# A change to a kernel

A Trainium2 kernel in raw Bass. Each change is traced through the code before it is run; then its result is given, and at the end why.

## The inputs

The reference program's inputs, by name, type and shape:

~~~text
L0_attn_x: float32 [4, 512, 128]
L0_attn_qkv_w: float32 [384, 128]
L0_attn_qkv_b: float32 [384]
L0_attn_proj_w: float32 [128, 128]
L0_attn_proj_b: float32 [128]
L0_ffn_w_gate: int32 [384, 128]
L0_ffn_w_up: int32 [384, 128]
L0_ffn_w_down: int32 [128, 384]
L1_attn_Wq: float32 [128, 128]
L1_attn_bq: float32 [128]
L1_attn_Wk: float32 [128, 128]
L1_attn_bk: float32 [128]
L1_attn_Wv: float32 [128, 128]
L1_attn_bv: float32 [128]
L1_attn_Wo: float32 [128, 128]
L1_attn_bo: float32 [128]
L1_attn_src_blocks: int32 [3]
L1_attn_tgt_blocks: int32 [3]
L1_ffn_gate_w: float32 [8, 128]
L1_ffn_gate_proj_w: float32 [8, 256, 128]
L1_ffn_up_proj_w: float32 [8, 256, 128]
L1_ffn_down_proj_w: float32 [8, 128, 256]
~~~

## The kernel

This version passes the check below. Parts that the changes do not touch are left out, as marked.

~~~python
from contextlib import ExitStack
import concourse.bass as bass
from concourse import mybir
F32 = mybir.dt.float32
BF16 = mybir.dt.bfloat16
I32 = mybir.dt.int32
ALU = mybir.AluOpType
ACT = mybir.ActivationFunctionType
AX_X = mybir.AxisListType.X
P = 128
EPS = 1e-5
MASKED = -1e30
def build(nc, x, wq, wk, wv, bq, bk, bv, wo, bo, wg_T, wu_T, wd_T, src_blocks, tgt_blocks, router_T, eg_T, eu_T,
          ed_T, out):
    B, S, D = x.shape
    H, HD = 16, 8
    NT = S // P
    U = 2 * B
    HID = wg_T.shape[1]
    HB = HID // P
    E, EH = eg_T.shape[1], eg_T.shape[2]
    EB = EH // P
    T = B * S
    CAP = int(1.25 * T / E)
    NB = S // 64
    QSCALE = HD ** -0.5
    NSRC = src_blocks.shape[0]
    PLACES = 2 * CAP
    JE = PLACES // P
    N_PLACES = E * PLACES
    ROW = D + 2
    HALF = PLACES // 2
    PROD_ROWS, MASK_ROW, M_ROW, ROWS = 48, 48, 56, 59
    SLOTS = (((0, 3, 1), (2, 5, 1)), ((3, 6, 2), (1, 6, 4)), ((4, 5, 1), (0, 1, 1)))
    z_dram = [[nc.dram_tensor(f"z{i}_{side}", (6, P, S), BF16, kind="Internal").ap() for side in range(2)]
              for i in range(2)]
    x_places = nc.dram_tensor("x_places", (N_PLACES + 2 * T, ROW), F32, kind="Internal").ap()
    y_tokens = nc.dram_tensor("y_tokens", (2 * T + N_PLACES, D), F32, kind="Internal").ap()
    with ExitStack() as ctx:
        def sb(name, shape, dt=F32):
            return ctx.enter_context(nc.sbuf_tensor(name, shape, dt))
        def sem(name):
            return ctx.enter_context(nc.semaphore(name))
        ident = sb("ident", [P, P])
# ... lines 45 to 47 left out
        zero_rows = sb("zero_rows", [NB, S], BF16)
        key_rows = sb("key_rows", [NB + 3, S], BF16)
# ... lines 50 to 81 left out
        part = [sb(f"part{i}", [P, 2, S], BF16) for i in range(3)]
        qk_f = sb("qk_f", [P, 2, S])
        QO = [sb(f"QO{i}", [P, H // 2, S], BF16) for i in range(3)]
        KO = [sb(f"KO{i}", [P, H // 2, S], BF16) for i in range(3)]
        Vp = [sb(f"Vp{i}", [P, NT, H, 32]) for i in range(2)]
        PT = sb("PT", [P, 4, 2, S])
# ... lines 88 to 96 left out
        h_all = sb("h_all", [P, 2 * EB * PLACES])
        h0_T = h_all[:, 0:HB * S].rearrange("p (i t) -> p i t", t=S)
        h1_T = h_all[:].rearrange("p (n i t) -> p n i t", n=2, i=EB)
        places = [sb(f"places{i}", [P, JE, D]) for i in range(2)]
        meta = sb("meta", [P, E, JE, 2])
        places_T = [sb(f"places_T{i}", [P, PLACES]) for i in range(2)]
        y_sb = [sb(f"y_sb{i}", [P, JE, D]) for i in range(2)]
        zero_f = sb("zero_f", [P, ROW])
        empty = sb("empty", [P, E * JE, 2])
        warm = sb("warm", [P, NT])
        neg_one = sb("neg_one", [P, NT])
        before = sb("before", [P, E, E], BF16)
# ... lines 109 to 128 left out
        ps = ctx.enter_context(nc.psum_tensor("ps", [P, 8, 512], F32))
        def ps_bf(bank):
            return ps[:, bank, :].bitcast(BF16)
        PV_BANK, SIDE = 6, 7
        first_loaded = sem("first_loaded")
        proj_loaded = sem("proj_loaded")
        ffn_loaded = sem("ffn_loaded")
        emptied = sem("emptied")
        empty_ready = sem("empty_ready")
        loaded = sem("loaded")
        x_loaded = [sem(f"x_loaded{b}") for b in range(B)]
        zeros = sem("zeros")
        consts = sem("consts")
        rows_set = sem("rows_set")
        cleared = sem("cleared")
        warmed = sem("warmed")
        first_ready = sem("first_ready")
        ready = sem("ready")
        pool_setup = sem("pool_setup")
# ... lines 148 to 158 left out
        xnT_ready = sem("xnT_ready")
        qk_ps = sem("qk_ps")
        qk_f_ready = sem("qk_f_ready")
        rest_ready = sem("rest_ready")
        part_ready = sem("part_ready")
        z_written = sem("z_written")
        first_rows = sem("first_rows")
        qk_rows = [sem(f"qk_rows{i}") for i in range(3)]
        v_ps = sem("v_ps")
        v_read = sem("v_read")
# ... lines 169 to 196 left out
        places_in = [sem(f"places_in{i}") for i in range(2)]
        places_ps = sem("places_ps")
        places_ready = sem("places_ready")
# ... lines 200 to 212 left out
        place_ready = sem("place_ready")
        route_links = sem("route_links")
        SLOTS_U = 16
        Z_WRITES, M_DMAS = 6, 2
        PAIRS_U, LEAD = 32, 24
        N_PAIRS = PAIRS_U * U
        EXPERTS_FROM = 4
        def layer(u):
            return u // B
        def seq(u):
            return u % B
# ... lines 224 to 229 left out
        def reads_of(u):
            return 16 * sum(4 if layer(v) == 0 else 32 for v in range(u % 3, u + 1, 3))
# ... lines 232 to 261 left out
        def pair_of(kind, n):
            return turn[kind, n] % 3
        def take_pair(pe, kind, n):
# ... lines 265 to 270 left out
            return i % 3
        def across(pair, a, z):
            return ps[:, 2 * pair:2 * pair + 2, :].rearrange("p k n -> p (k n)")[:, a:z]
        def empty_places(sp):
            sp.wait_ge(empty_ready, 2)
            dst = x_places[0:N_PLACES].rearrange("(e p j) d -> p e j d", p=P, j=JE)
            for e in range(E):
                sp.dma_start(dst[:, e, :, 0:D], zero_f[:, 0:D].unsqueeze(1).to_broadcast([P, JE, D])).then_inc(emptied, 16)
                sp.dma_start(dst[:, e, :, D:ROW], empty[:, e * JE:(e + 1) * JE, :]).then_inc(emptied, 16)
            for k in range(2):
                sp.dma_start(y_tokens[k * T:(k + 1) * T].rearrange("(p n) d -> p n d", p=P),
                             zero_f[:, 0:D].unsqueeze(1).to_broadcast([P, T // P, D])).then_inc(emptied, 16)
        N_EMPTIED = 16 * (2 * E + 2)
        def load_places(sp, e):
            if e == 0:
                sp.wait_ge(scattered, 16 * 2 * NT * B)
            if e >= 2:
                sp.wait_ge(places_ps, e - 1)
            src = x_places[e * PLACES:(e + 1) * PLACES].rearrange("(p j) d -> p j d", j=JE)
            sp.dma_start(places[e % 2][:], src[:, :, 0:D]).then_inc(places_in[e % 2], 16)
        def load_meta(sp):
            src = x_places[0:N_PLACES].rearrange("(e p j) d -> p e j d", p=P, j=JE)
            for e in range(E):
                sp.dma_start(meta[:, e], src[:, e, :, D:ROW]).then_inc(meta_in, 16)
        def results_of(pair):
            t = (Vp[0][:].rearrange("p k h f -> p (k h f)"), h_all[:])[pair]
# ... lines 297 to 312 left out
        def operand_writes(sp, p, side):
            if p >= 2 and side == 0:
                sp.wait_ge(qk_rows[(p - 2) % 3], reads_of(p - 2))
                if p == 2:
                    sp.wait_ge(first_rows, 16 * 4)
            for i in range(3):
                sp.wait_ge(part_ready, 6 * p + 3 * side + i + 1)
                a, z, step = SLOTS[i][side]
                dst = z_dram[p % 2][side].rearrange("s m t -> m s t")[:, a:z:step, :]
                n = len(range(a, z, step))
                sp.dma_start(dst, part[i][:, side, :].unsqueeze(1).to_broadcast([P, n, S])).then_inc(z_written, 16)
        def operand_reads_0(sp, p):
            sp.wait_ge(z_written, 16 * Z_WRITES * (p + 1))
            if p >= 3:
                sp.wait_ge(exp_done, 32 * (p - 2))
            src = [z_dram[p % 2][side].rearrange("s (d h) t -> (s d) h t", h=H) for side in range(2)]
            if p == 0:
                for a, landed in ((0, first_rows), (4, qk_rows[0])):
                    for half in range(2):
                        for side, t in ((0, QO), (1, KO)):
                            sp.dma_start(t[0][64 * half:64 * half + PROD_ROWS, a:a + 4],
                                         src[side][:, 8 * half + a:8 * half + a + 4, :]).then_inc(landed, 16)
            else:
                for half in range(2):
                    for side, t in ((0, QO), (1, KO)):
                        sp.dma_start(t[p % 3][64 * half:64 * half + PROD_ROWS],
                                     src[side][:, 8 * half:8 * half + 8, :]).then_inc(qk_rows[p % 3], 16)
        def operand_reads_1(sp, p, half):
            if half == 0:
                sp.wait_ge(z_written, 16 * Z_WRITES * (p + 1))
                sp.wait_ge(exp_done, 32 * (p - 2))
            for j in range(8):
                for side, t in ((0, QO), (1, KO)):
                    rows = t[p % 3][64 * half:64 * half + PROD_ROWS, j, :]
                    src = z_dram[p % 2][side].rearrange("s (d c) (h t) -> h (s d) c t", c=H, t=32)[8 * half + j]
                    sp.dma_start(rows.rearrange("p (c t) -> p c t", c=H), src).then_inc(qk_rows[p % 3], 16)
            if p < B + 3:
                sp.wait_ge(mask_ready, 1)
                dst = QO[p % 3][64 * half + MASK_ROW:64 * half + MASK_ROW + NB]
                src = mask_q[:].rearrange("p c b t -> p (c b t)").unsqueeze(1).to_broadcast([NB, 8, S])
                sp.dma_start(dst, src).then_inc(mask_rows, 16)
        def max_rows(sp, u, a):
            sp.wait_ge(mT_ready, 2 * u + a + 1)
            for half in range(2):
                row = 64 * half + M_ROW
                sp.dma_start(QO[u % 3][row:row + 3, 4 * a:4 * a + 4, :],
                             mT[12 * half:12 * half + 12, a, :]).then_inc(m_rows[a], 16)
        def sync_unit(sp, u):
# ... lines 361 to 381 left out
                load_places(sp, 7)
            if p < U and layer(p) == 1:
                operand_reads_1(sp, p, 1)
            if u == 0:
                empty_places(sp)
        def deviation(pool, p):
            pool.wait_ge(mv_ready, p + 1)
            pool.tensor_tensor(var_eps[:], mv[:, :, 1], eps_t[:], ALU.add).then_inc(rstd_ready, 1)
            pool.wait_ge(rstd_ready, 2 * p + 1)
            if p >= 1:
                pool.wait_ge(xn_ready, p)
            pool.tensor_tensor(rstd[:], var_eps[:], neg_half[:], ALU.pow).then_inc(rstd_ready, 1)
        def normalize(eng, p):
            eng.wait_ge(rstd_ready, 2 * p + 2)
            if p >= 2:
                eng.wait_ge(xnT_ps, p - 1)
            if p >= B + 2:
                eng.wait_ge(scattered, 16 * 2 * NT * (p - 1 - B))
            for t in range(NT):
                last = eng.tensor_scalar(xe[p % 2][:, t, 0, 0:D], xs[p][:, t, :], mv[:, t, 0:1], rstd[:, t:t + 1],
                                         ALU.subtract, ALU.mult)
            last.then_inc(xn_ready, 1)
# ... lines 404 to 417 left out
        def send_results(pool, e):
            if e == 0:
                pool.wait_ge(meta_in, 16 * E)
            pool.wait_ge(y_copied, e + 1)
            for j in range(JE):
                pool.wait_ge(exp_done, 2 * result_slot(e) + 2 + j)
                pool.indirect_dma_start(out=y_tokens[:], out_offset=bass.IndirectOffsetOnAxis(
                    ap=meta[:].bitcast(I32)[:, e, j, 0:1], axis=0), in_=y_sb[e % 2][:, j, :],
                    in_offset=None).then_inc(y_sent[e % 2], 16)
        def parts(eng, p, side):
            base, k = 6 * p + 3 * side, 2 * p + side
            f = qk_f[:, side, :]
            eng.wait_ge(qk_f_ready, k + 1)
            if p >= 1:
                eng.wait_ge(z_written, 16 * Z_WRITES * p)
            eng.tensor_copy(part[0][:, side, :], f).then_inc(part_ready, 1)
            eng.wait_ge(part_ready, base + 1)
            eng.tensor_tensor(f, f, part[0][:, side, :], ALU.subtract).then_inc(rest_ready, 1)
            eng.wait_ge(rest_ready, k + 1)
            eng.tensor_copy(part[1][:, side, :], f).then_inc(part_ready, 1)
            eng.wait_ge(part_ready, base + 2)
            eng.tensor_tensor(part[2][:, side, :], f, part[1][:, side, :], ALU.subtract).then_inc(part_ready, 1)
        def split_max(pool, u, a):
            bt = 2 * u + a
            m, r = (v[:, a].rearrange("p t (h j) -> p t h j", h=2) for v in (mx, mr))
            q = mp[:, a]
            pool.wait_ge(max_read, PAIRS_U // 2 * (bt + 1))
            if bt >= 2:
                pool.wait_ge(mT_ps, bt - 1)
            pool.tensor_copy(q[:, :, :, 0, :], m).then_inc(m_chain, 1)
            pool.wait_ge(m_chain, 3 * bt + 1)
            pool.tensor_tensor(r, m, q[:, :, :, 0, :], ALU.subtract).then_inc(m_chain, 1)
            pool.wait_ge(m_chain, 3 * bt + 2)
            pool.tensor_copy(q[:, :, :, 1, :], r).then_inc(m_chain, 1)
            pool.wait_ge(m_chain, 3 * bt + 3)
            pool.tensor_tensor(q[:, :, :, 2, :], r, q[:, :, :, 1, :], ALU.subtract).then_inc(m_split, 1)
        def residual_base(pool, u):
            L = layer(u)
# ... lines 456 to 527 left out
        def pool_unit(pool, u, route, masks):
# ... lines 529 to 532 left out
            if spread:
                scatter(pool, n, (0, 1), u, 0)
            split_max(pool, u, 1)
            if u == 0:
                dequantize(pool)
                empty_setup_pool(pool)
            if u == 1:
                pool.wait_ge(loaded, N_LOAD)
                pool.wait_ge(consts, N_CONST)
                scale_q(pool, 1).then_inc(ready, 1)
                mask_table(pool, masks)
            if p < U:
                parts(pool, p, 0)
                if spread:
# ... lines 547 to 564 left out
                split_max(pool, n, 0)
            if u == U - 2:
                send_results(pool, 1)
            if f < U and layer(f) == 1:
                choose_experts(pool, f, route)
            if p == U - 1:
                scatter(pool, p, (1, 2, 3), u, 12)
# ... lines 572 to 576 left out
        def qk_mm(pe, p, side, bank):
            pe.wait_ge(xnT_ready, p + 1)
            w = (w_q, w_k)[side][layer(p)]
            pe.matmul(ps[:, bank, :], w[:], xnT[p % 4][:], start=True, stop=True).then_inc(qk_ps, 1)
# ... lines 581 to 592 left out
        def value_bias(pe):
            pe.wait_ge(proj_loaded, 16 * 3)
            pe.matmul(ps[:, PV_BANK, 0:D], b_v0[:].to_broadcast([P, P]), w_proj[0][:], start=True, stop=True).then_inc(
                v_bias_ps, 1)
        def max_mms(pe, q):
            u, m = q // PAIRS_U, q % PAIRS_U
            s, qt, jj = m // 8, m % 8 // 2, m % 2
            if m == 0:
                if u == 0:
                    pe.wait_ge(first_rows, 16 * 4)
                else:
                    pe.wait_ge(qk_rows[u % 3], reads_of(u))
                if B <= u < B + 3:
                    pe.wait_ge(mask_rows, 32 * (u - B + 1))
            if q == PAIRS_U // 2:
                pe.wait_ge(qk_rows[0], reads_of(0))
            pair = take_pair(pe, "max", q)
            rows = PROD_ROWS if layer(u) == 0 else M_ROW
            for half in range(2):
                mm = pe.matmul(ps[:, 2 * pair + half, :], rows_of(QO[u % 3], half, 2 * s + jj, rows, (qt, qt + 1)),
                               rows_of(KO[u % 3], half, 2 * s + jj, rows, (0, NT)), start=True, stop=True)
            mm.then_inc(max_ps, 1)
        def max_transposes(pe, u, a):
            pe.wait_ge(m_split, 2 * u + a + 1)
            for t in range(NT):
                last = pe.transpose(ps_bf(SIDE)[0:24, t * P:(t + 1) * P],
                                    mp[:, a, t].rearrange("p h i j -> p (h i j)"), ident_bf[:])
            last.then_inc(mT_ps, 1)
# ... lines 621 to 682 left out
        def out_mms(pe, u, tiles):
            L = layer(u)
# ... lines 685 to 760 left out
                        pe.wait_ge(lg_ready, seq(f) + 1)
                max_transposes(pe, n, 0)
        def tensor_unit(pe, u):
            pe.wait_ge(m_rows[0], 16 * M_DMAS * (u + 1))
            for slot in range(SLOTS_U):
                if slot == 8:
                    pe.wait_ge(m_rows[1], 16 * M_DMAS * (u + 1))
                maxima = pairs_at(u, slot)
                score_mms(pe, u, slot, 0)
# ... lines 770 to 797 left out
        def xnT_copy(act, p, bank):
            act.wait_ge(xnT_ps, p + 1)
            act.copy(xnT[p % 4][:], ps[:, bank, :]).then_inc(xnT_ready, 1)
        def qk_copy(act, p, side, bank):
            act.wait_ge(qk_ps, 2 * p + side + 1)
            if p >= 1:
                act.wait_ge(part_ready, 6 * (p - 1) + 3 * side + 3)
            act.activation(qk_f[:, side, :], ps[:, bank, :], ACT.Identity,
                           bias=(b_q, b_k)[side][layer(p)][:]).then_inc(qk_f_ready, 1)
        def maxima_copy(act, u, a):
            act.wait_ge(mT_ps, 2 * u + a + 1)
            if u >= 1:
                act.wait_ge(m_rows[a], 16 * M_DMAS * u)
            act.copy(mT[:, a, :], ps_bf(SIDE)[0:24, 0:S]).then_inc(mT_ready, 1)
        def exponential(act, e):
            act.wait_ge(st_ps, e + 1)
# ... lines 814 to 822 left out
        def half_tanh(act, L, g):
# ... lines 824 to 827 left out
            elif L == 1:
                act.wait_ge(h_ready[0], HB * B)
            act.activation(th[:, g % 2, 0:n], ps[:, 2 * pair_of(f"gate{L}", g), 0:n], ACT.Tanh, scale=0.5).then_inc(
                tanh_done[L], 1)
        def places_copy(act, e):
            act.wait_ge(places_ps, e + 1)
            if e >= 2:
                act.wait_ge(up_ps[1], 4 * (e - 1))
            act.copy(places_T[e % 2][:], across(pair_of("places", e), 0, PLACES)).then_inc(places_ready, 1)
        def result_copy(act, e):
            act.wait_ge(expert_ps, e + 1)
            if e == 0:
                act.wait_ge(meta_in, 16 * E)
            if e >= 2:
                act.wait_ge(y_sent[e % 2], 16 * JE * (e // 2))
            for j in range(JE):
                last = act.activation(y_sb[e % 2][:, j, :], across(pair_of("expert", e), j * P, (j + 1) * P),
# ... lines 845 to 903 left out
        def statistics(dve, p):
            if p < B:
                dve.wait_ge(x_loaded[p], 16)
            else:
                dve.wait_ge(unit_done, p - B + 1)
            for t in range(NT):
                last = dve.bn_stats(stats[:, t, :], xs[p][:, t, :])
            last.then_inc(stats_done, 1)
            dve.wait_ge(stats_done, p + 1)
            if p >= 1:
                dve.wait_ge(xn_ready, p)
            for t in range(NT):
                last = dve.bn_aggr(mv[:, t, :], stats[:, t, :])
            last.then_inc(mv_ready, 1)
        def read_v(dve, p, bank):
            dve.wait_ge(v_ps, p + 1)
            if p >= 2:
                dve.wait_ge(pv_done, SLOTS_U * (p - 1))
            if p == 0:
                dve.wait_ge(cleared, N_CLEARED)
            for c in range(2):
                cols = slice(HD * c, HD * c + HD)
                if layer(p) == 0:
# ... lines 927 to 938 left out
        def add_value_bias(dve):
            dve.wait_ge(v_bias_ps, 1)
            dve.tensor_tensor(b_proj[0][:], ps[:, PV_BANK, 0:D], b_proj[0][:], ALU.add).then_inc(v_bias_added, 1)
        def read_max(dve, q):
            u, m = q // PAIRS_U, q % PAIRS_U
            s, qt, jj = m // 8, m % 8 // 2, m % 2
            a = s // 2
            if m % 16 == 0 and u >= 1:
                dve.wait_ge(m_split, 2 * u + a - 1)
            pair = pair_of("max", q)
            col = 2 * (s % 2) + jj
            dve.wait_ge(max_ps, q + 1)
            dve.tensor_reduce(mx[:, a, qt, col:col + 5:4], ps[:, 2 * pair:2 * pair + 2, :], AX_X, ALU.max,
                              negate=True).then_inc(max_read, 1)
# ... lines 953 to 1045 left out
        proj_loads = [(b_v0[:], bv[0][:, None]), (w_proj[0][:], wo[0]),
                      (b_proj[0][:], bo[0][None, :].to_broadcast([P, D]))]
        ffn_loads = [(wg[:].bitcast(I32), wg_T), (wu[:].bitcast(I32), wu_T), (wd[:].bitcast(I32), wd_T.rearrange("(b p) d -> p b d", p=P))]
# ... lines 1049 to 1056 left out
        N_LOAD, N_FIRST = 16 * len(loads), 16 * len(first_loads)
        def load_x(sp, b):
            sp.dma_start(xs[b][:], x[b].rearrange("(t p) d -> p t d", p=P)).then_inc(x_loaded[b], 16)
        def first_setup_pool(pool):
            pool.memset(eps_t[:], EPS).then_inc(zeros, 1)
            pool.memset(neg_half[:], -0.5).then_inc(zeros, 1)
            pool.wait_ge(zeros, 2)
            for n, t in enumerate((ident, ident_bf)):
                pool.memset(t[:], 0.0).then_inc(consts, 1)
                pool.wait_ge(consts, 2 * n + 1)
                pool.affine_select(out=t[:], in_=t[:], compare_op=ALU.not_equal, fill=1.0, base=0,
                                   pattern=[[-1, P]], channel_multiplier=1).then_inc(consts, 1)
        def rows_setup_pool(pool):
            pool.memset(zero_rows[:], 0.0).then_inc(consts, 1)
            pool.memset(key_rows[:], 1.0).then_inc(consts, 1)
            pool.wait_ge(consts, N_IDENT + 2)
            pool.tensor_copy(key_rows[0:NB].rearrange("p (c b t) -> p c b t", c=H, b=NB),
                             ident[0:NB, 0:NB].unsqueeze(1).unsqueeze(3).to_broadcast([NB, H, NB, 4])).then_inc(
                                 consts, 1)
        N_IDENT, N_ROWS, N_CONST, N_CLEARED = 4, 7, 18, 6
        def values_setup_pool(pool):
            for v in Vp:
                pool.memset(v[:], 0.0).then_inc(cleared, 1)
            pool.wait_ge(cleared, 2)
            for v in Vp:
                for c in range(2):
                    pool.memset(v[:].rearrange("p t (ri c j) f -> p c (t ri) j f", c=2, j=2)[
                        :, c, :, :, 16 + c:17 + c], 1.0).then_inc(cleared, 1)
        def setup_pool(pool):
            pool.memset(ones_bf[:], 1.0).then_inc(pool_setup, 1)
            pool.memset(tri[:], 1.0).then_inc(consts, 1)
            pool.wait_ge(consts, N_ROWS + 1)
            pool.affine_select(out=tri[:], in_=tri[:], compare_op=ALU.is_ge, fill=0.0, base=0,
                               pattern=[[1, P]], channel_multiplier=-1).then_inc(consts, 1)
            pool.memset(neg_one[:], -1.0).then_inc(consts, 1)
            pool.memset(carry[:, 0, :], 0.0).then_inc(consts, 1)
            pool.memset(before[:], 1.0).then_inc(consts, 1)
            pool.wait_ge(consts, N_ROWS + 5)
            pool.affine_select(out=before[:], in_=before[:], compare_op=ALU.is_ge, fill=0.0, base=-1,
                               pattern=[[1, E], [-1, E]], channel_multiplier=0).then_inc(consts, 1)
            pool.iota(blk_q[:], pattern=[[1, NB]], base=0, channel_multiplier=0,
                      allow_small_or_imprecise_dtypes=True).then_inc(consts, 1)
            pool.iota(blk_k[:], pattern=[[0, NB]], base=0, channel_multiplier=1,
                      allow_small_or_imprecise_dtypes=True).then_inc(consts, 1)
            pool.iota(place_base[:], pattern=[[0, NT], [CAP, 2], [PLACES, E]], base=-1, channel_multiplier=0,
                      allow_small_or_imprecise_dtypes=True).then_inc(consts, 1)
            pool.iota(dest_0[:], pattern=[[P, NT], [T, 2]], base=0, channel_multiplier=1,
                      allow_small_or_imprecise_dtypes=True).then_inc(consts, 1)
            pool.iota(dump_0[:], pattern=[[P, NT], [T, 2]], base=N_PLACES, channel_multiplier=1,
                      allow_small_or_imprecise_dtypes=True).then_inc(consts, 1)
        def empty_setup_pool(pool):
            pool.memset(zero_f[:], 0.0).then_inc(empty_ready, 1)
            pool.memset(empty[:], 0.0).then_inc(pool_setup, 1)
            pool.wait_ge(pool_setup, 5)
            pool.iota(empty[:].bitcast(I32).rearrange("p (e j) c -> p e j c", j=JE)[:, :, :, 0],
                      pattern=[[PLACES, E], [1, JE]], base=2 * T, channel_multiplier=JE).then_inc(empty_ready, 1)
        def dequantize(pool):
            pool.wait_ge(ffn_loaded, 16 * len(ffn_loads))
            for n_w, f in enumerate((wg, wu, wd)):
                pool.tensor_copy(f[:], f[:].bitcast(I32)).then_inc(pool_setup, 1)
                pool.wait_ge(pool_setup, n_w + 2)
                last = pool.tensor_scalar(f[:], f[:], 1.0 / 127.0, None, ALU.mult)
            last.then_inc(ready, 1)
        def scale_q(eng, L):
            eng.tensor_scalar(w_q[L][:], w_q[L][:], QSCALE, None, ALU.mult)
            return eng.tensor_scalar(b_q[L][:], b_q[L][:], QSCALE, None, ALU.mult)
        def row_constants(sp, i):
            sp.wait_ge(consts, N_ROWS)
            for half in range(2):
                lo = 64 * half + MASK_ROW
                sp.dma_start(QO[i][lo:lo + NB], zero_rows[:].unsqueeze(1).to_broadcast([NB, 8, S])).then_inc(
                    rows_set, 16)
                sp.dma_start(KO[i][lo:lo + NB + 3], key_rows[:].unsqueeze(1).to_broadcast([NB + 3, 8, S])).then_inc(
                    rows_set, 16)
        N_ROW_DMAS = 12
        def mask_table(pool, chain):
            pool.tensor_copy(st_f[:], st_i[:]).then_inc(mask_in, 1)
            pool.wait_ge(mask_in, 1)
# ... lines 1135 to 1154 left out
        def _(sp):
            load_x(sp, 0)
            for dst, src in first_loads:
                sp.dma_start(dst, src).then_inc(first_loaded, 16)
            load_x(sp, 1)
            operand_writes(sp, 0, 0)
            operand_writes(sp, 0, 1)
            operand_reads_0(sp, 0)
            row_constants(sp, 0)
            for dst, src in proj_loads:
                sp.dma_start(dst, src).then_inc(proj_loaded, 16)
            load_x(sp, 2)
            operand_writes(sp, 1, 0)
            operand_writes(sp, 1, 1)
            operand_reads_0(sp, 1)
            row_constants(sp, 1)
            row_constants(sp, 2)
            max_rows(sp, 0, 0)
            for dst, src in ffn_loads:
                sp.dma_start(dst, src).then_inc(ffn_loaded, 16)
            load_x(sp, 3)
            for dst, src in loads:
                sp.dma_start(dst, src).then_inc(loaded, 16)
            for u in range(U):
                sync_unit(sp, u)
            for pair in range(2):
                load_results(sp, pair)
            for b in range(B):
                store(sp, b)
            sp.wait_ge(stored, 16 * B)
        @block.gpsimd
        def _(pool):
            first_setup_pool(pool)
            deviation(pool, 0)
            rows_setup_pool(pool)
            deviation(pool, 1)
            normalize(pool, 1)
            values_setup_pool(pool)
            parts(pool, 1, 0)
            parts(pool, 1, 1)
            deviation(pool, 2)
            normalize(pool, 2)
            split_max(pool, 0, 0)
            setup_pool(pool)
            residual_base(pool, 0)
            route, masks = Chain(pool, route_links), Chain(pool, mask_links)
            for u in range(U):
                pool_unit(pool, u, route, masks)
            for e in range(3, E):
                send_results(pool, e)
        @block.vector
        def _(dve):
            statistics(dve, 0)
            dve.wait_ge(first_loaded, N_FIRST)
            scale_q(dve, 0).then_inc(first_ready, 1)
            normalize(dve, 0)
            statistics(dve, 1)
            parts(dve, 0, 0)
            parts(dve, 0, 1)
            read_v(dve, 0, 5)
            for q in range(10):
                read_max(dve, q)
            statistics(dve, 2)
            for q in range(10, 16):
                read_max(dve, q)
            add_value_bias(dve)
            for q in range(16, LEAD):
                read_max(dve, q)
            for u in range(U):
                vector_unit(dve, u)
            last_vector(dve)
        @block.scalar
        def _(act):
            act.wait_ge(zeros, 1)
            act.activation(warm[:], eps_t[:], ACT.Exp).then_inc(warmed, 1)
            xnT_copy(act, 0, SIDE)
            qk_copy(act, 0, 0, PV_BANK)
            qk_copy(act, 0, 1, 4)
            xnT_copy(act, 1, SIDE)
            qk_copy(act, 1, 0, SIDE)
            qk_copy(act, 1, 1, SIDE)
            maxima_copy(act, 0, 0)
            for u in range(U):
                scalar_unit(act, u)
            last_scalar(act)
        @block.tensor
        def _(pe):
            pe.wait_ge(consts, N_IDENT)
            xnT_mms(pe, 0, SIDE)
            pe.wait_ge(first_ready, 1)
            qk_mm(pe, 0, 0, PV_BANK)
            qk_mm(pe, 0, 1, 4)
            v_mms(pe, 0, 5)
            xnT_mms(pe, 1, SIDE)
            qk_mm(pe, 1, 0, SIDE)
            pe.wait_ge(v_read, 1)
            for q in range(5):
                max_mms(pe, q)
            pe.wait_ge(qk_f_ready, 3)
            qk_mm(pe, 1, 1, SIDE)
            for q in range(5, 10):
                max_mms(pe, q)
            for q in range(10, 16):
                max_mms(pe, q)
            value_bias(pe)
            for q in range(16, 20):
                max_mms(pe, q)
            pe.wait_ge(qk_f_ready, 4)
            max_transposes(pe, 0, 0)
            for q in range(20, LEAD):
                max_mms(pe, q)
            pe.wait_ge(v_bias_added, 1)
            pe.wait_ge(rows_set, 16 * N_ROW_DMAS)
            pe.wait_ge(mT_ready, 1)
            for u in range(U):
                tensor_unit(pe, u)
            last_tensor(pe)
def kernel(L0_attn_x, L0_attn_qkv_w, L0_attn_qkv_b, L0_attn_proj_w, L0_attn_proj_b, L0_ffn_w_gate, L0_ffn_w_up,
# ... lines 1273 to 1289 left out
    arrays = {
# ... lines 1291 to 1296 left out
        "bv": np.stack([heads_grouped(np.tile(qkv_b[None, 256:384], (128, 1)))[:, 0], blocks_last(L1_attn_bv)]),
# ... lines 1298 to 1306 left out
    args = {n: nc.dram_tensor("in_" + n, a.shape, mybir.dt.from_np(a.dtype), kind="ExternalInput").ap()
            for n, a in arrays.items()}
    out = nc.dram_tensor("out_y", arrays["x"].shape, F32, kind="ExternalOutput").ap()
# ... lines 1310 to 1313 left out
~~~

## The check

Each version is built for the chip and then run in the instruction-level simulator with its race detector on. The run must end, and the outputs must be finite and agree with the reference within bounds. A version can fail by a data race, a semaphore race, a deadlock, NaN or inf, wrong values, a read of memory that it has not written, or a refusal by the build. The simulator fills memory that was never written with NaN and refuses most reads of bytes that still belong to an earlier tile.

## Change 1, to the kernel above

~~~diff
--- before.py
+++ after.py
@@ -97,12 +97,14 @@
         h_all = sb("h_all", [P, 2 * EB * PLACES])
         h0_T = h_all[:, 0:HB * S].rearrange("p (i t) -> p i t", t=S)
         h1_T = h_all[:].rearrange("p (n i t) -> p n i t", n=2, i=EB)
-        places = [sb(f"places{i}", [P, JE, D]) for i in range(2)]
+        expert_io = sb("expert_io", [P, 6 * PLACES])
+        places, y_sb = ([expert_io[:, n * PLACES:(n + 1) * PLACES].rearrange("p (j d) -> p j d", d=D)
+                         for n in range(first, first + 2)] for first in (0, 2))
+        places_T = [expert_io[:, n * PLACES:(n + 1) * PLACES] for n in range(4, 6)]
+        N_FILL = E // 2 * JE * ROW
+        fill = expert_io[:, 0:N_FILL]
+        fill_zero = expert_io[:, N_FILL:N_FILL + 8 * D]
         meta = sb("meta", [P, E, JE, 2])
-        places_T = [sb(f"places_T{i}", [P, PLACES]) for i in range(2)]
-        y_sb = [sb(f"y_sb{i}", [P, JE, D]) for i in range(2)]
-        zero_f = sb("zero_f", [P, ROW])
-        empty = sb("empty", [P, E * JE, 2])
         warm = sb("warm", [P, NT])
         neg_one = sb("neg_one", [P, NT])
         before = sb("before", [P, E, E], BF16)
@@ -139,7 +141,8 @@
         x_loaded = [sem(f"x_loaded{b}") for b in range(B)]
         zeros = sem("zeros")
         consts = sem("consts")
-        rows_set = sem("rows_set")
+        rows_made = sem("rows_made")
+        rows_set = [sem(f"rows_set{i}") for i in range(3)]
         cleared = sem("cleared")
         warmed = sem("warmed")
         first_ready = sem("first_ready")
@@ -159,10 +162,10 @@
         xnT_ready = sem("xnT_ready")
         qk_ps = sem("qk_ps")
         qk_f_ready = sem("qk_f_ready")
-        rest_ready = sem("rest_ready")
-        part_ready = sem("part_ready")
-        z_written = sem("z_written")
-        first_rows = sem("first_rows")
+        rest_ready = [sem(f"rest_ready{side}") for side in range(2)]
+        part_ready = [sem(f"part_ready{side}") for side in range(2)]
+        z_written = [sem(f"z_written{side}") for side in range(2)]
+        first_rows = [sem(f"first_rows{i}") for i in range(2)]
         qk_rows = [sem(f"qk_rows{i}") for i in range(3)]
         v_ps = sem("v_ps")
         v_read = sem("v_read")
@@ -213,7 +216,7 @@
         place_ready = sem("place_ready")
         route_links = sem("route_links")
         SLOTS_U = 16
-        Z_WRITES, M_DMAS = 6, 2
+        Z_WRITES, M_DMAS = 3, 2
         PAIRS_U, LEAD = 32, 24
         N_PAIRS = PAIRS_U * U
         EXPERTS_FROM = 4
@@ -271,23 +274,23 @@
             return i % 3
         def across(pair, a, z):
             return ps[:, 2 * pair:2 * pair + 2, :].rearrange("p k n -> p (k n)")[:, a:z]
-        def empty_places(sp):
-            sp.wait_ge(empty_ready, 2)
-            dst = x_places[0:N_PLACES].rearrange("(e p j) d -> p e j d", p=P, j=JE)
-            for e in range(E):
-                sp.dma_start(dst[:, e, :, 0:D], zero_f[:, 0:D].unsqueeze(1).to_broadcast([P, JE, D])).then_inc(emptied, 16)
-                sp.dma_start(dst[:, e, :, D:ROW], empty[:, e * JE:(e + 1) * JE, :]).then_inc(emptied, 16)
-            for k in range(2):
-                sp.dma_start(y_tokens[k * T:(k + 1) * T].rearrange("(p n) d -> p n d", p=P),
-                             zero_f[:, 0:D].unsqueeze(1).to_broadcast([P, T // P, D])).then_inc(emptied, 16)
-        N_EMPTIED = 16 * (2 * E + 2)
+        def empty_places(sp, part):
+            sp.wait_ge(empty_ready, part + 1)
+            if part == 0:
+                for k in range(2):
+                    sp.dma_start(y_tokens[k * T:(k + 1) * T].rearrange("(p m n) d -> p m (n d)", p=P, n=8),
+                                 fill_zero.unsqueeze(1).to_broadcast([P, T // P // 8, 8 * D])).then_inc(emptied, 16)
+            first = part * (E // 2) * PLACES
+            sp.dma_start(x_places[first:first + E // 2 * PLACES].rearrange("(e p j) d -> p e (j d)", p=P, j=JE),
+                         fill.rearrange("p (e n) -> p e n", e=E // 2)).then_inc(emptied, 16)
+        N_EMPTIED = 16 * 4
         def load_places(sp, e):
             if e == 0:
                 sp.wait_ge(scattered, 16 * 2 * NT * B)
             if e >= 2:
                 sp.wait_ge(places_ps, e - 1)
             src = x_places[e * PLACES:(e + 1) * PLACES].rearrange("(p j) d -> p j d", j=JE)
-            sp.dma_start(places[e % 2][:], src[:, :, 0:D]).then_inc(places_in[e % 2], 16)
+            sp.dma_start(places[e % 2], src[:, :, 0:D]).then_inc(places_in[e % 2], 16)
         def load_meta(sp):
             src = x_places[0:N_PLACES].rearrange("(e p j) d -> p e j d", p=P, j=JE)
             for e in range(E):
@@ -314,32 +317,37 @@
             if p >= 2 and side == 0:
                 sp.wait_ge(qk_rows[(p - 2) % 3], reads_of(p - 2))
                 if p == 2:
-                    sp.wait_ge(first_rows, 16 * 4)
+                    for landed in first_rows:
+                        sp.wait_ge(landed, 16 * 4)
             for i in range(3):
-                sp.wait_ge(part_ready, 6 * p + 3 * side + i + 1)
+                sp.wait_ge(part_ready[side], 3 * p + i + 1)
                 a, z, step = SLOTS[i][side]
                 dst = z_dram[p % 2][side].rearrange("s m t -> m s t")[:, a:z:step, :]
                 n = len(range(a, z, step))
-                sp.dma_start(dst, part[i][:, side, :].unsqueeze(1).to_broadcast([P, n, S])).then_inc(z_written, 16)
+                sp.dma_start(dst, part[i][:, side, :].unsqueeze(1).to_broadcast([P, n, S])).then_inc(
+                    z_written[side], 16)
         def operand_reads_0(sp, p):
-            sp.wait_ge(z_written, 16 * Z_WRITES * (p + 1))
             if p >= 3:
                 sp.wait_ge(exp_done, 32 * (p - 2))
-            src = [z_dram[p % 2][side].rearrange("s (d h) t -> (s d) h t", h=H) for side in range(2)]
-            if p == 0:
-                for a, landed in ((0, first_rows), (4, qk_rows[0])):
-                    for half in range(2):
-                        for side, t in ((0, QO), (1, KO)):
-                            sp.dma_start(t[0][64 * half:64 * half + PROD_ROWS, a:a + 4],
-                                         src[side][:, 8 * half + a:8 * half + a + 4, :]).then_inc(landed, 16)
-            else:
+            for half in range(2):
+                for side, t in ((0, QO), (1, KO)):
+                    if half == 0:
+                        sp.wait_ge(z_written[side], 16 * Z_WRITES * (p + 1))
+                    src = z_dram[p % 2][side].rearrange("s (d h) t -> (s d) h t", h=H)
+                    sp.dma_start(t[p % 3][64 * half:64 * half + PROD_ROWS],
+                                 src[:, 8 * half:8 * half + 8, :]).then_inc(qk_rows[p % 3], 16)
+        def first_reads(sp):
+            for side, a, n, landed in ((0, 0, 2, first_rows[0]), (0, 2, 2, first_rows[1]), (1, 0, 2, first_rows[0]),
+                                       (1, 2, 2, first_rows[1]), (0, 4, 4, qk_rows[0]), (1, 4, 4, qk_rows[0])):
+                sp.wait_ge(z_written[side], 16 * Z_WRITES)
+                src = z_dram[0][side].rearrange("s (d h) t -> (s d) h t", h=H)
                 for half in range(2):
-                    for side, t in ((0, QO), (1, KO)):
-                        sp.dma_start(t[p % 3][64 * half:64 * half + PROD_ROWS],
-                                     src[side][:, 8 * half:8 * half + 8, :]).then_inc(qk_rows[p % 3], 16)
+                    sp.dma_start((QO, KO)[side][0][64 * half:64 * half + PROD_ROWS, a:a + n],
+                                 src[:, 8 * half + a:8 * half + a + n, :]).then_inc(landed, 16)
         def operand_reads_1(sp, p, half):
             if half == 0:
-                sp.wait_ge(z_written, 16 * Z_WRITES * (p + 1))
+                for side in range(2):
+                    sp.wait_ge(z_written[side], 16 * Z_WRITES * (p + 1))
                 sp.wait_ge(exp_done, 32 * (p - 2))
             for j in range(8):
                 for side, t in ((0, QO), (1, KO)):
@@ -382,8 +390,8 @@
                 load_places(sp, 7)
             if p < U and layer(p) == 1:
                 operand_reads_1(sp, p, 1)
-            if u == 0:
-                empty_places(sp)
+            if u < 2:
+                empty_places(sp, u)
         def deviation(pool, p):
             pool.wait_ge(mv_ready, p + 1)
             pool.tensor_tensor(var_eps[:], mv[:, :, 1], eps_t[:], ALU.add).then_inc(rstd_ready, 1)
@@ -425,18 +433,18 @@
                     ap=meta[:].bitcast(I32)[:, e, j, 0:1], axis=0), in_=y_sb[e % 2][:, j, :],
                     in_offset=None).then_inc(y_sent[e % 2], 16)
         def parts(eng, p, side):
-            base, k = 6 * p + 3 * side, 2 * p + side
+            base, k = 3 * p, 2 * p + side
             f = qk_f[:, side, :]
             eng.wait_ge(qk_f_ready, k + 1)
             if p >= 1:
-                eng.wait_ge(z_written, 16 * Z_WRITES * p)
-            eng.tensor_copy(part[0][:, side, :], f).then_inc(part_ready, 1)
-            eng.wait_ge(part_ready, base + 1)
-            eng.tensor_tensor(f, f, part[0][:, side, :], ALU.subtract).then_inc(rest_ready, 1)
-            eng.wait_ge(rest_ready, k + 1)
-            eng.tensor_copy(part[1][:, side, :], f).then_inc(part_ready, 1)
-            eng.wait_ge(part_ready, base + 2)
-            eng.tensor_tensor(part[2][:, side, :], f, part[1][:, side, :], ALU.subtract).then_inc(part_ready, 1)
+                eng.wait_ge(z_written[side], 16 * Z_WRITES * p)
+            eng.tensor_copy(part[0][:, side, :], f).then_inc(part_ready[side], 1)
+            eng.wait_ge(part_ready[side], base + 1)
+            eng.tensor_tensor(f, f, part[0][:, side, :], ALU.subtract).then_inc(rest_ready[side], 1)
+            eng.wait_ge(rest_ready[side], p + 1)
+            eng.tensor_copy(part[1][:, side, :], f).then_inc(part_ready[side], 1)
+            eng.wait_ge(part_ready[side], base + 2)
+            eng.tensor_tensor(part[2][:, side, :], f, part[1][:, side, :], ALU.subtract).then_inc(part_ready[side], 1)
         def split_max(pool, u, a):
             bt = 2 * u + a
             m, r = (v[:, a].rearrange("p t (h j) -> p t h j", h=2) for v in (mx, mr))
@@ -533,14 +541,8 @@
             if spread:
                 scatter(pool, n, (0, 1), u, 0)
             split_max(pool, u, 1)
-            if u == 0:
-                dequantize(pool)
-                empty_setup_pool(pool)
-            if u == 1:
-                pool.wait_ge(loaded, N_LOAD)
-                pool.wait_ge(consts, N_CONST)
-                scale_q(pool, 1).then_inc(ready, 1)
-                mask_table(pool, masks)
+            if u < 2:
+                empty_setup_pool(pool, u)
             if p < U:
                 parts(pool, p, 0)
                 if spread:
@@ -565,6 +567,11 @@
                 split_max(pool, n, 0)
             if u == U - 2:
                 send_results(pool, 1)
+            if u == 0:
+                pool.wait_ge(loaded, N_LOAD)
+                pool.wait_ge(consts, N_CONST)
+                scale_q(pool, 1).then_inc(ready, 1)
+                mask_table(pool, masks)
             if f < U and layer(f) == 1:
                 choose_experts(pool, f, route)
             if p == U - 1:
@@ -599,11 +606,13 @@
             s, qt, jj = m // 8, m % 8 // 2, m % 2
             if m == 0:
                 if u == 0:
-                    pe.wait_ge(first_rows, 16 * 4)
+                    pe.wait_ge(first_rows[0], 16 * 4)
                 else:
                     pe.wait_ge(qk_rows[u % 3], reads_of(u))
                 if B <= u < B + 3:
                     pe.wait_ge(mask_rows, 32 * (u - B + 1))
+            if q == PAIRS_U // 4:
+                pe.wait_ge(first_rows[1], 16 * 4)
             if q == PAIRS_U // 2:
                 pe.wait_ge(qk_rows[0], reads_of(0))
             pair = take_pair(pe, "max", q)
@@ -761,6 +770,8 @@
                         pe.wait_ge(lg_ready, seq(f) + 1)
                 max_transposes(pe, n, 0)
         def tensor_unit(pe, u):
+            if u < 3:
+                pe.wait_ge(rows_set[u], 16 * N_ROW_DMAS)
             pe.wait_ge(m_rows[0], 16 * M_DMAS * (u + 1))
             for slot in range(SLOTS_U):
                 if slot == 8:
@@ -801,7 +812,7 @@
         def qk_copy(act, p, side, bank):
             act.wait_ge(qk_ps, 2 * p + side + 1)
             if p >= 1:
-                act.wait_ge(part_ready, 6 * (p - 1) + 3 * side + 3)
+                act.wait_ge(part_ready[side], 3 * p)
             act.activation(qk_f[:, side, :], ps[:, bank, :], ACT.Identity,
                            bias=(b_q, b_k)[side][layer(p)][:]).then_inc(qk_f_ready, 1)
         def maxima_copy(act, u, a):
@@ -833,7 +844,7 @@
             act.wait_ge(places_ps, e + 1)
             if e >= 2:
                 act.wait_ge(up_ps[1], 4 * (e - 1))
-            act.copy(places_T[e % 2][:], across(pair_of("places", e), 0, PLACES)).then_inc(places_ready, 1)
+            act.copy(places_T[e % 2], across(pair_of("places", e), 0, PLACES)).then_inc(places_ready, 1)
         def result_copy(act, e):
             act.wait_ge(expert_ps, e + 1)
             if e == 0:
@@ -919,8 +930,8 @@
             dve.wait_ge(v_ps, p + 1)
             if p >= 2:
                 dve.wait_ge(pv_done, SLOTS_U * (p - 1))
-            if p == 0:
-                dve.wait_ge(cleared, N_CLEARED)
+            if p < 2:
+                dve.wait_ge(cleared, N_CLEARED * (p + 1))
             for c in range(2):
                 cols = slice(HD * c, HD * c + HD)
                 if layer(p) == 0:
@@ -1066,32 +1077,32 @@
                 pool.wait_ge(consts, 2 * n + 1)
                 pool.affine_select(out=t[:], in_=t[:], compare_op=ALU.not_equal, fill=1.0, base=0,
                                    pattern=[[-1, P]], channel_multiplier=1).then_inc(consts, 1)
-        def rows_setup_pool(pool):
-            pool.memset(zero_rows[:], 0.0).then_inc(consts, 1)
-            pool.memset(key_rows[:], 1.0).then_inc(consts, 1)
-            pool.wait_ge(consts, N_IDENT + 2)
-            pool.tensor_copy(key_rows[0:NB].rearrange("p (c b t) -> p c b t", c=H, b=NB),
-                             ident[0:NB, 0:NB].unsqueeze(1).unsqueeze(3).to_broadcast([NB, H, NB, 4])).then_inc(
-                                 consts, 1)
-        N_IDENT, N_ROWS, N_CONST, N_CLEARED = 4, 7, 18, 6
-        def values_setup_pool(pool):
-            for v in Vp:
-                pool.memset(v[:], 0.0).then_inc(cleared, 1)
-            pool.wait_ge(cleared, 2)
-            for v in Vp:
-                for c in range(2):
-                    pool.memset(v[:].rearrange("p t (ri c j) f -> p c (t ri) j f", c=2, j=2)[
-                        :, c, :, :, 16 + c:17 + c], 1.0).then_inc(cleared, 1)
+        def rows_setup(dve):
+            dve.memset(zero_rows[:], 0.0).then_inc(rows_made, 1)
+            dve.memset(key_rows[:], 1.0).then_inc(rows_made, 1)
+            dve.wait_ge(rows_made, 2)
+            dve.wait_ge(consts, N_IDENT)
+            dve.tensor_copy(key_rows[0:NB].rearrange("p (c b t) -> p c b t", c=H, b=NB),
+                            ident[0:NB, 0:NB].unsqueeze(1).unsqueeze(3).to_broadcast([NB, H, NB, 4])).then_inc(
+                                rows_made, 1)
+        N_IDENT, N_CONST, N_CLEARED = 4, 15, 3
+        def values_setup_pool(pool, i):
+            v = Vp[i]
+            pool.memset(v[:], 0.0).then_inc(cleared, 1)
+            pool.wait_ge(cleared, N_CLEARED * i + 1)
+            for c in range(2):
+                pool.memset(v[:].rearrange("p t (ri c j) f -> p c (t ri) j f", c=2, j=2)[
+                    :, c, :, :, 16 + c:17 + c], 1.0).then_inc(cleared, 1)
         def setup_pool(pool):
             pool.memset(ones_bf[:], 1.0).then_inc(pool_setup, 1)
             pool.memset(tri[:], 1.0).then_inc(consts, 1)
-            pool.wait_ge(consts, N_ROWS + 1)
+            pool.wait_ge(consts, N_IDENT + 1)
             pool.affine_select(out=tri[:], in_=tri[:], compare_op=ALU.is_ge, fill=0.0, base=0,
                                pattern=[[1, P]], channel_multiplier=-1).then_inc(consts, 1)
             pool.memset(neg_one[:], -1.0).then_inc(consts, 1)
             pool.memset(carry[:, 0, :], 0.0).then_inc(consts, 1)
             pool.memset(before[:], 1.0).then_inc(consts, 1)
-            pool.wait_ge(consts, N_ROWS + 5)
+            pool.wait_ge(consts, N_IDENT + 5)
             pool.affine_select(out=before[:], in_=before[:], compare_op=ALU.is_ge, fill=0.0, base=-1,
                                pattern=[[1, E], [-1, E]], channel_multiplier=0).then_inc(consts, 1)
             pool.iota(blk_q[:], pattern=[[1, NB]], base=0, channel_multiplier=0,
@@ -1104,12 +1115,15 @@
                       allow_small_or_imprecise_dtypes=True).then_inc(consts, 1)
             pool.iota(dump_0[:], pattern=[[P, NT], [T, 2]], base=N_PLACES, channel_multiplier=1,
                       allow_small_or_imprecise_dtypes=True).then_inc(consts, 1)
-        def empty_setup_pool(pool):
-            pool.memset(zero_f[:], 0.0).then_inc(empty_ready, 1)
-            pool.memset(empty[:], 0.0).then_inc(pool_setup, 1)
-            pool.wait_ge(pool_setup, 5)
-            pool.iota(empty[:].bitcast(I32).rearrange("p (e j) c -> p e j c", j=JE)[:, :, :, 0],
-                      pattern=[[PLACES, E], [1, JE]], base=2 * T, channel_multiplier=JE).then_inc(empty_ready, 1)
+        def empty_setup_pool(pool, part):
+            if part == 0:
+                pool.memset(expert_io[:, 0:N_FILL + 8 * D], 0.0).then_inc(pool_setup, 1)
+                pool.wait_ge(pool_setup, 5)
+            else:
+                pool.wait_ge(emptied, 16 * 3)
+            pool.iota(fill.bitcast(I32).rearrange("p (e j d) -> p e j d", e=E // 2, d=ROW)[:, :, :, D],
+                      pattern=[[PLACES, E // 2], [1, JE]], base=2 * T + part * (E // 2) * PLACES,
+                      channel_multiplier=JE).then_inc(empty_ready, 1)
         def dequantize(pool):
             pool.wait_ge(ffn_loaded, 16 * len(ffn_loads))
             for n_w, f in enumerate((wg, wu, wd)):
@@ -1121,14 +1135,14 @@
             eng.tensor_scalar(w_q[L][:], w_q[L][:], QSCALE, None, ALU.mult)
             return eng.tensor_scalar(b_q[L][:], b_q[L][:], QSCALE, None, ALU.mult)
         def row_constants(sp, i):
-            sp.wait_ge(consts, N_ROWS)
+            sp.wait_ge(rows_made, 3)
             for half in range(2):
                 lo = 64 * half + MASK_ROW
                 sp.dma_start(QO[i][lo:lo + NB], zero_rows[:].unsqueeze(1).to_broadcast([NB, 8, S])).then_inc(
-                    rows_set, 16)
+                    rows_set[i], 16)
                 sp.dma_start(KO[i][lo:lo + NB + 3], key_rows[:].unsqueeze(1).to_broadcast([NB + 3, 8, S])).then_inc(
-                    rows_set, 16)
-        N_ROW_DMAS = 12
+                    rows_set[i], 16)
+        N_ROW_DMAS = 4
         def mask_table(pool, chain):
             pool.tensor_copy(st_f[:], st_i[:]).then_inc(mask_in, 1)
             pool.wait_ge(mask_in, 1)
@@ -1157,21 +1171,21 @@
             for dst, src in first_loads:
                 sp.dma_start(dst, src).then_inc(first_loaded, 16)
             load_x(sp, 1)
+            load_x(sp, 2)
+            for dst, src in proj_loads:
+                sp.dma_start(dst, src).then_inc(proj_loaded, 16)
             operand_writes(sp, 0, 0)
             operand_writes(sp, 0, 1)
-            operand_reads_0(sp, 0)
+            first_reads(sp)
             row_constants(sp, 0)
-            for dst, src in proj_loads:
-                sp.dma_start(dst, src).then_inc(proj_loaded, 16)
-            load_x(sp, 2)
+            for dst, src in ffn_loads:
+                sp.dma_start(dst, src).then_inc(ffn_loaded, 16)
             operand_writes(sp, 1, 0)
             operand_writes(sp, 1, 1)
             operand_reads_0(sp, 1)
+            max_rows(sp, 0, 0)
             row_constants(sp, 1)
             row_constants(sp, 2)
-            max_rows(sp, 0, 0)
-            for dst, src in ffn_loads:
-                sp.dma_start(dst, src).then_inc(ffn_loaded, 16)
             load_x(sp, 3)
             for dst, src in loads:
                 sp.dma_start(dst, src).then_inc(loaded, 16)
@@ -1185,17 +1199,18 @@
         @block.gpsimd
         def _(pool):
             first_setup_pool(pool)
+            values_setup_pool(pool, 0)
             deviation(pool, 0)
-            rows_setup_pool(pool)
             deviation(pool, 1)
             normalize(pool, 1)
-            values_setup_pool(pool)
+            setup_pool(pool)
             parts(pool, 1, 0)
             parts(pool, 1, 1)
             deviation(pool, 2)
             normalize(pool, 2)
+            values_setup_pool(pool, 1)
+            dequantize(pool)
             split_max(pool, 0, 0)
-            setup_pool(pool)
             residual_base(pool, 0)
             route, masks = Chain(pool, route_links), Chain(pool, mask_links)
             for u in range(U):
@@ -1204,6 +1219,7 @@
                 send_results(pool, e)
         @block.vector
         def _(dve):
+            rows_setup(dve)
             statistics(dve, 0)
             dve.wait_ge(first_loaded, N_FIRST)
             scale_q(dve, 0).then_inc(first_ready, 1)
@@ -1212,13 +1228,9 @@
             parts(dve, 0, 0)
             parts(dve, 0, 1)
             read_v(dve, 0, 5)
-            for q in range(10):
-                read_max(dve, q)
             statistics(dve, 2)
-            for q in range(10, 16):
-                read_max(dve, q)
             add_value_bias(dve)
-            for q in range(16, LEAD):
+            for q in range(LEAD):
                 read_max(dve, q)
             for u in range(U):
                 vector_unit(dve, u)
@@ -1247,24 +1259,17 @@
             v_mms(pe, 0, 5)
             xnT_mms(pe, 1, SIDE)
             qk_mm(pe, 1, 0, SIDE)
-            pe.wait_ge(v_read, 1)
-            for q in range(5):
-                max_mms(pe, q)
             pe.wait_ge(qk_f_ready, 3)
             qk_mm(pe, 1, 1, SIDE)
-            for q in range(5, 10):
-                max_mms(pe, q)
-            for q in range(10, 16):
-                max_mms(pe, q)
             value_bias(pe)
-            for q in range(16, 20):
+            pe.wait_ge(v_read, 1)
+            for q in range(20):
                 max_mms(pe, q)
             pe.wait_ge(qk_f_ready, 4)
             max_transposes(pe, 0, 0)
             for q in range(20, LEAD):
                 max_mms(pe, q)
             pe.wait_ge(v_bias_added, 1)
-            pe.wait_ge(rows_set, 16 * N_ROW_DMAS)
             pe.wait_ge(mT_ready, 1)
             for u in range(U):
                 tensor_unit(pe, u)
~~~

### Trace

1. The diff, in its order.
- `expert_io` [P, 6*PLACES] replaces `places`, `y_sb`, `places_T`, `zero_f` and `empty`; `fill` and `fill_zero` are views on it.
- `rows_set` is split by i and `rows_made` is new. `rest_ready`, `part_ready` and `z_written` are split by side, `first_rows` in two, and `Z_WRITES` becomes 3.
- `empty_places` takes a part, with 4 DMAs in all. `operand_writes`, `operand_reads_0`, `operand_reads_1`, `parts` and `qk_copy` take the new semaphores; `first_reads` is new.
- In `pool_unit`, `dequantize` leaves, `scale_q(pool, 1)` and `mask_table` move to the end of u=0, and `empty_setup_pool` runs in u=0 and 1.
- `max_mms` waits at q=0, 8, 16. `tensor_unit` waits `rows_set[u]`. `read_v` waits `cleared` in two steps.
- Row constants move to Vector, `Vp` clearing is split, and `consts` is renumbered. The preambles of sync, Pool, Vector and PE are reordered.

2. Sizes. `load_places(sp, 7)` and `load_x(sp, 3)` suggest E=8 and B=4; a 2 KiB bank suggests S=512, and the xnT copy suggests D=128. Then T=2048, CAP=320, PLACES=640, JE=5, ROW=130. `N_FILL` = 4\*5\*130 = 2600 and `fill_zero` ends at 3624, inside 3840. Six 640-column views end at 3840 and do not overlap each other. SBUF use shrinks, by `zero_f` and `empty`.

3. Does `fill` hold the rows that `empty` and `zero_f` held? The memset covers 0:3624 and raises `pool_setup`. The iota view is [P,4,5] at column D, with value 2T + part\*2560 + 640e + j + 5p. That equals the old row number. Column D+1 stays zero. The x_places view `p e (j d)` has runs of 650, as does `fill`. The y_tokens view is [128, 2, 1024] against a broadcast [128, 2, 1024]. The contents match.

4. Count of `pool_setup`: `ones_bf` gives 1, the three copies in `dequantize` give 2, 3, 4 (waits n_w+2), the memset gives 5, and the wait is 5. `setup_pool` now precedes `dequantize` and `empty_setup_pool` follows, so this order holds.

5. May the part 1 iota overwrite `fill` while part 0 is still being sent? Part 0 issues two y_tokens DMAs and one x_places DMA, so 48. Pool waits `pool.wait_ge(emptied, 16 * 3)`, and the fourth DMA cannot start before `empty_ready` 2. All three full increments are therefore needed, the completion meaning the Trainium skill gives in its DMA page.

6. Who writes `expert_io` next? `load_places(0)` waits for all of `scattered`. The scatter wait on `N_EMPTIED` is in left-out lines, and the constant 16\*4 agrees with 3+1 DMAs. `places_T` and `y_sb` are written only after experts' work on those loads. No overlap in time appears.

7. Can Pool in u=1 hang on `emptied`? Sync reaches part 0 at the end of unit 0. Its printed needs are `empty_ready` 1 (Pool unit 0, after `split_max(0,1)`) and parts p, made in Pool's same unit. Lines 361 to 381 are left out. Nothing printed makes sync unit 0 need Pool past `split_max(1,1)`.

8. Parts, side 0. p=0 raises `part_ready[0]` to 3, and three writes bring `z_written[0]` to 48. p=1 on Pool waits `z_written[0]` 48, copies to 4, waits 3+1=4, waits `rest_ready[0]` 2, copies to 5, waits 5, and ends at 6. p=7 starts at 21 and ends at 24. `qk_copy` for p waits 3p, which is the third increment of p-1, on the last reader of `qk_f`. Each write set of p+1 starts only after 48\*(p+1) was seen, so early increments cannot fill a wait.

9. Z reads. `operand_reads_0` waits side 0, reads it, waits side 1 and reads it, both in half 0; half 1 follows both. `operand_reads_1` waits on both. Overwriting `z_dram[0]` at p=2 waits `qk_rows[0]` 64 and both `first_rows` at 64. `first_reads` gives each `first_rows` 2 sides \* 2 halves = 4 DMAs and `qk_rows[0]` 4, and `reads_of(0)` = 64.

10. Are the first maxima covered? Index 2s+jj: q 0..7 use j 0,1; q 8..15 use j 2,3; q 16..31 use j 4..7. The waits fall at 0, `PAIRS_U // 4` = 8, and 16, and match the columns a=0, 2, 4 that were read.

11. Row constants. Vector memsets give `rows_made` 1 and 2, the copy waits 2 and `consts` 4 for `ident`, and gives 3; sync waits 3. Each i has 4 DMAs, so 64. `tensor_unit(u)` waits for u=0,1,2 before its scores. For layer 1 lookahead at u=4 on slot 1, PE has already waited in unit 1. Mask rows for p=4 overwrite QO[1] rows 48..55 after `exp_done` 64, which follows unit 1's scores. `score_mms` is left out, but its unit argument is u. The Vector operands are SBUF with three free dimensions, starting at partition 0.

12. `consts`: 4 from identities, tri 5 (wait 5), select 6, neg_one 7, carry 8, before 9 (wait 9), select 10, five iotas reach 15 = `N_CONST`.

13. `cleared`: Vp[0] gives 1 (wait 1), 3. Vp[1] gives 4 (wait 4), 6. `read_v` waits 3 for p=0 and 6 for p=1. p=2 returns to Vp[0], already clear.

14. PSUM in the new PE order. Bank 6 held qk(0,0); `value_bias` now writes it after `qk_f_ready` 3, so `qk_copy(0,0)` has read it. Bank 7: qk(1,1) follows `qk_f_ready` 3, and the transposes follow 4. Banks 4 and 5, taken at q=2, were read before `qk_f_ready` 2 and `v_read` 1, both already waited on. `v_read` still precedes the first `max_mms`. `value_bias` keeps its `proj_loaded` wait.

15. Is there a cycle in the preamble? Vector `statistics(2)` needs `xn_ready` 2 from Pool `normalize(1)`, which needs only `statistics(1)` and `deviation(1)`. `add_value_bias` needs PE's `value_bias`, which needs `qk_f_ready` 3, hence `parts(0,0)`, earlier on Vector, and `proj_loaded`, issued by sync before its first part wait. Pool `parts(1,1)` needs `qk_f_ready` 4, which needs PE and `part_ready[1]` 3. `dequantize` needs `ffn_loaded`, issued before `operand_writes(1,0)`. `split_max(0,0)` needs `max_read` 16: PE runs to q=19 on `first_rows` and `qk_rows[0]`, already issued. Sync's `max_rows(0,0)` then gets `mT_ready` 1 without needing row constants 1 or 2. No cycle.

16. Moved Pool work. In u=0 Pool waits `loaded`, whose DMAs sync issues before `sync_unit(0)`. `ready` still gets 1 from `dequantize`, then 2. `mask_ready` is needed from p=4. The inner lines of `mask_table` are partly left out.

17. Weighing: no fault is found. The riskiest access is the second iota into `fill`, aliased with the expert buffers; `pool.wait_ge(emptied, 16 * 3)` closes it, and the `N_EMPTIED` count of 64 covers the last send. What remains uncertain lies in left-out scatter and sync lines. The forecast is that the version passes.

Verdict before the run: it passes the check (chance of passing: 88 in 100).

### Result

The version passed the check. It also gave the right result on a Trainium2 chip.

## Why change 1 passed

A near version failed with a semaphore race:

~~~text
SemaphoreRace: Pool (I-534) increments semaphore 136:part_ready from 6 to 7 and is not ordered after DVE (I-1670)'s wait for it >= 4, which can be met by DVE (I-1668) (incremented it to 4) and also by this update: on hardware the wait may pass after either.
~~~

From that version to this one:

~~~diff
--- before.py
+++ after.py
@@ -163,6 +163,6 @@
         qk_ps = sem("qk_ps")
         qk_f_ready = sem("qk_f_ready")
-        rest_ready = sem("rest_ready")
-        part_ready = sem("part_ready")
+        rest_ready = [sem(f"rest_ready{side}") for side in range(2)]
+        part_ready = [sem(f"part_ready{side}") for side in range(2)]
         z_written = [sem(f"z_written{side}") for side in range(2)]
         first_rows = [sem(f"first_rows{i}") for i in range(2)]
@@ -321,5 +321,5 @@
                         sp.wait_ge(landed, 16 * 4)
             for i in range(3):
-                sp.wait_ge(part_ready, 6 * p + 3 * side + i + 1)
+                sp.wait_ge(part_ready[side], 3 * p + i + 1)
                 a, z, step = SLOTS[i][side]
                 dst = z_dram[p % 2][side].rearrange("s m t -> m s t")[:, a:z:step, :]
@@ -434,16 +434,16 @@
                     in_offset=None).then_inc(y_sent[e % 2], 16)
         def parts(eng, p, side):
-            base, k = 6 * p + 3 * side, 2 * p + side
+            base, k = 3 * p, 2 * p + side
             f = qk_f[:, side, :]
             eng.wait_ge(qk_f_ready, k + 1)
             if p >= 1:
                 eng.wait_ge(z_written[side], 16 * Z_WRITES * p)
-            eng.tensor_copy(part[0][:, side, :], f).then_inc(part_ready, 1)
-            eng.wait_ge(part_ready, base + 1)
-            eng.tensor_tensor(f, f, part[0][:, side, :], ALU.subtract).then_inc(rest_ready, 1)
-            eng.wait_ge(rest_ready, k + 1)
-            eng.tensor_copy(part[1][:, side, :], f).then_inc(part_ready, 1)
-            eng.wait_ge(part_ready, base + 2)
-            eng.tensor_tensor(part[2][:, side, :], f, part[1][:, side, :], ALU.subtract).then_inc(part_ready, 1)
+            eng.tensor_copy(part[0][:, side, :], f).then_inc(part_ready[side], 1)
+            eng.wait_ge(part_ready[side], base + 1)
+            eng.tensor_tensor(f, f, part[0][:, side, :], ALU.subtract).then_inc(rest_ready[side], 1)
+            eng.wait_ge(rest_ready[side], p + 1)
+            eng.tensor_copy(part[1][:, side, :], f).then_inc(part_ready[side], 1)
+            eng.wait_ge(part_ready[side], base + 2)
+            eng.tensor_tensor(part[2][:, side, :], f, part[1][:, side, :], ALU.subtract).then_inc(part_ready[side], 1)
         def split_max(pool, u, a):
             bt = 2 * u + a
@@ -813,5 +813,5 @@
             act.wait_ge(qk_ps, 2 * p + side + 1)
             if p >= 1:
-                act.wait_ge(part_ready, 6 * (p - 1) + 3 * side + 3)
+                act.wait_ge(part_ready[side], 3 * p)
             act.activation(qk_f[:, side, :], ps[:, bank, :], ACT.Identity,
                            bias=(b_q, b_k)[side][layer(p)][:]).then_inc(qk_f_ready, 1)
~~~

The easiest place to break is between `parts(dve, 0, 1)` and `parts(pool, 1, 0)`, on two engines. Pool's side 0 is now gated by `eng.wait_ge(z_written[side], 16 * Z_WRITES * p)`, 48 at p=1, which says nothing about Vector's side 1. The third input wait, `qk_f_ready` 3, also follows from side 0 being finished. So the two calls may overlap.

In the near version both raised one `part_ready`. Vector's side 1 has `base` 3 and waits for 4. Pool's first copy at p=1 makes 6 into 7, and nothing orders it after that wait or after the increment to 4 that the wait counts. These are the message's wait `>= 4` and its increment from 6 to 7. The old kernel was protected by one `z_written`: its wait for 96 needed all six writes, side 1's included.

Here `.then_inc(part_ready[side], 1)` sends Pool's increment to side 0's semaphore, while Vector waits on side 1's. Within a side, Pool waits for 48 on `z_written[side]`, which needs Sync to have seen `part_ready[side]` 3, after Vector's own waits. `qk_copy` waits for `3 * p` before the `qk_f_ready` that Pool needs. The rule behind the message: an increment that can meet a wait without being counted by it must be ordered after the wait or after the increments that the wait counts.

The trace in hindsight. The forecast was right. Step 8 comes nearest to the decisive place: its side 0 counts (3, then 4 to 6; 21 to 24 at p=7) and the `qk_copy` wait of 3p recount correctly. It traced side 0 alone and never asked whether Pool's p=1, side 0 can overlap Vector's p=0, side 1, which is what the split semaphores make safe. Its remark on early increments covers only the write sets. Step 6 rested on the left-out `scatter`, step 7 on left-out lines of `sync_unit`, step 11 on `score_mms`, step 14 on the body of `take_pair`, and step 16 on `mask_table`. The pass settles those doubts for the checker, and the chip run gave the right result.

To carry over. When one shared semaphore is split by side so that two engines may overlap, check every other semaphore that both sides still raise: the removed wait may have been the only thing ordering one engine's increment after the other engine's wait or after the increments that this wait counts.
